# The set of first-pass routing rounds over which the expert-weight conversion to fp16 high and low parts is spread

A Trainium2 kernel in raw Bass, reviewed for correctness before it was run.

## The reference

~~~python
import numpy as np
import jax
import jax.numpy as jnp
def _softmax(x, axis=-1):
    return jax.nn.softmax(x, axis=axis)
def _gelu(x):
    return jax.nn.gelu(x, approximate=True)
def _silu(x):
    return jax.nn.silu(x)
def _sigmoid(x):
    return jax.nn.sigmoid(x)
def _layernorm(x, axis=-1, eps=1e-05):
    m = jnp.mean(x, axis=axis, keepdims=True)
    v = jnp.var(x, axis=axis, keepdims=True)
    return (x - m) / jnp.sqrt(v + eps)
def _scatter_add(tgt, idx, src, axis=0):
    return tgt.at[idx].add(src)
def _segment_sum(src, seg, n):
    return jax.ops.segment_sum(src, seg, n)
kernel_name = 'mk_macaron_d1_jaxref_r4_77af8a'
def setup_inputs(seed: int=0):
    np.random.seed(seed)
    _w = jnp.asarray
    def _L0_attn_setup():
        import jax, jax.numpy as jnp
        import numpy as np
        import math
        B, S, HID = (2, 1000, 256)
        H, W, STRIDE = (16, 128, 64)
        D = HID // H
        key = jax.random.key(seed)
        ks = jax.random.split(key, 10)
        std = 0.02
        inp = {'hidden_states': jax.random.normal(ks[0], (B, S, HID), dtype=jnp.float32), 'Wq': jax.random.normal(ks[1], (HID, HID), dtype=jnp.float32) * std, 'bq': jnp.zeros((HID,), dtype=jnp.float32), 'Wk': jax.random.normal(ks[2], (HID, HID), dtype=jnp.float32) * std, 'bk': jnp.zeros((HID,), dtype=jnp.float32), 'Wv': jax.random.normal(ks[3], (HID, HID), dtype=jnp.float32) * std, 'bv': jnp.zeros((HID,), dtype=jnp.float32), 'Wo': jax.random.normal(ks[4], (HID, HID), dtype=jnp.float32) * std, 'bo': jnp.zeros((HID,), dtype=jnp.float32), 'pos_bias': jax.random.normal(ks[5], (H, W, W), dtype=jnp.float32) * std}
        return inp
    _L0_attn_in = _L0_attn_setup()
    def _L0_ffn_setup():
        import jax, jax.numpy as jnp
        import numpy as np
        D_MODEL = 256
        FFN_DIM = 512
        NUM_EXPERTS = 8
        NUM_GROUPS = 4
        EXPERTS_PER_GROUP = NUM_EXPERTS // NUM_GROUPS
        TOP_K = 2
        GROUPS_TOP_K = 1
        EPS = 1e-09
        def _topk_normalized(scores, k):
            vals, idx = jax.lax.top_k(scores, k)
            vals = vals / (jnp.sum(vals, axis=-1, keepdims=True) + EPS)
            return (vals, idx)
        key = jax.random.key(seed)
        ks = jax.random.split(key, 6)
        B, S = (2, 256)
        x = jax.random.normal(ks[0], (B, S, D_MODEL), dtype=jnp.float32)
        sd = 0.02
        macro_w = jax.random.normal(ks[1], (D_MODEL, NUM_GROUPS), dtype=jnp.float32) * sd
        micro_w = jax.random.normal(ks[2], (NUM_GROUPS, D_MODEL, EXPERTS_PER_GROUP), dtype=jnp.float32) * sd
        gate_w = jax.random.normal(ks[3], (NUM_EXPERTS, D_MODEL, FFN_DIM), dtype=jnp.float32) * sd
        up_w = jax.random.normal(ks[4], (NUM_EXPERTS, D_MODEL, FFN_DIM), dtype=jnp.float32) * sd
        down_w = jax.random.normal(ks[5], (NUM_EXPERTS, FFN_DIM, D_MODEL), dtype=jnp.float32) * sd
        return {'x': x, 'macro_w': macro_w, 'micro_w': micro_w, 'gate_w': gate_w, 'up_w': up_w, 'down_w': down_w}
    _L0_ffn_in = _L0_ffn_setup()
    _d = {'L0_attn_hidden_states': _L0_attn_in['hidden_states'], 'L0_attn_Wq': _L0_attn_in['Wq'], 'L0_attn_bq': _L0_attn_in['bq'], 'L0_attn_Wk': _L0_attn_in['Wk'], 'L0_attn_bk': _L0_attn_in['bk'], 'L0_attn_Wv': _L0_attn_in['Wv'], 'L0_attn_bv': _L0_attn_in['bv'], 'L0_attn_Wo': _L0_attn_in['Wo'], 'L0_attn_bo': _L0_attn_in['bo'], 'L0_attn_pos_bias': _L0_attn_in['pos_bias'], 'L0_ffn_macro_w': _L0_ffn_in['macro_w'], 'L0_ffn_micro_w': _L0_ffn_in['micro_w'], 'L0_ffn_gate_w': _L0_ffn_in['gate_w'], 'L0_ffn_up_w': _L0_ffn_in['up_w'], 'L0_ffn_down_w': _L0_ffn_in['down_w']}
    _x0 = _d['L0_attn_hidden_states']
    _d['L0_attn_hidden_states'] = jax.random.normal(jax.random.fold_in(jax.random.key(seed), 1), (8, 512, 256), dtype=_x0.dtype)
    del _x0
    return _d
def reference(L0_attn_hidden_states, L0_attn_Wq, L0_attn_bq, L0_attn_Wk, L0_attn_bk, L0_attn_Wv, L0_attn_bv, L0_attn_Wo, L0_attn_bo, L0_attn_pos_bias, L0_ffn_macro_w, L0_ffn_micro_w, L0_ffn_gate_w, L0_ffn_up_w, L0_ffn_down_w):
    def _L0_attn_ref(hidden_states, Wq, bq, Wk, bk, Wv, bv, Wo, bo, pos_bias):
        import jax, jax.numpy as jnp
        import numpy as np
        import math
        B, S, HID = (2, 1000, 256)
        H, W, STRIDE = (16, 128, 64)
        D = HID // H
        Bb, Ss, Hid = hidden_states.shape
        scale = 1.0 / math.sqrt(D)
        def split_heads(x):
            return x.reshape(Bb, Ss, H, D).transpose(0, 2, 1, 3)
        q = split_heads(hidden_states @ Wq + bq)
        k = split_heads(hidden_states @ Wk + bk)
        v = split_heads(hidden_states @ Wv + bv)
        n_win = (Ss - W) // STRIDE + 1
        starts = jnp.arange(n_win) * STRIDE
        idx = starts[:, None] + jnp.arange(W)
        qw = q[:, :, idx]
        kw = k[:, :, idx]
        vw = v[:, :, idx]
        scores = jnp.einsum('bhnqd,bhnkd->bhnqk', qw, kw) * scale + pos_bias[None, :, None]
        probs = jax.nn.softmax(scores, axis=-1)
        ow = jnp.einsum('bhnqk,bhnkd->bhnqd', probs, vw)
        flat = idx.reshape(-1)
        merged = jnp.zeros((Bb, H, Ss, D), dtype=ow.dtype).at[:, :, flat].add(ow.reshape(Bb, H, -1, D))
        counts = jnp.zeros((Ss,), dtype=jnp.float32).at[flat].add(1.0)
        ls = Ss - W
        qt, kt, vt = (q[:, :, ls:], k[:, :, ls:], v[:, :, ls:])
        st = jnp.einsum('bhqd,bhkd->bhqk', qt, kt) * scale + pos_bias[None]
        ot = jnp.einsum('bhqk,bhkd->bhqd', jax.nn.softmax(st, axis=-1), vt)
        merged = merged.at[:, :, ls:].add(ot)
        counts = counts.at[ls:].add(1.0)
        merged = merged / jnp.clip(counts, 1.0, None)[None, None, :, None]
        ctx = merged.transpose(0, 2, 1, 3).reshape(Bb, Ss, Hid)
        return ctx @ Wo + bo
    def _L0_ffn_ref(x, macro_w, micro_w, gate_w, up_w, down_w):
        import jax, jax.numpy as jnp
        import numpy as np
        D_MODEL = 256
        FFN_DIM = 512
        NUM_EXPERTS = 8
        NUM_GROUPS = 4
        EXPERTS_PER_GROUP = NUM_EXPERTS // NUM_GROUPS
        TOP_K = 2
        GROUPS_TOP_K = 1
        EPS = 1e-09
        def _topk_normalized(scores, k):
            vals, idx = jax.lax.top_k(scores, k)
            vals = vals / (jnp.sum(vals, axis=-1, keepdims=True) + EPS)
            return (vals, idx)
        B, S, D = x.shape
        T = B * S
        xf = x.reshape(T, D)
        macro_scores = jax.nn.sigmoid(xf @ macro_w)
        mv, mi = _topk_normalized(macro_scores, GROUPS_TOP_K)
        macro_full = jnp.sum(jax.nn.one_hot(mi, NUM_GROUPS, dtype=xf.dtype) * mv[..., None], axis=1)
        micro_scores = jax.nn.sigmoid(jnp.einsum('td,gde->tge', xf, micro_w))
        uv, ui = _topk_normalized(micro_scores, TOP_K)
        micro_full = jnp.sum(jax.nn.one_hot(ui, EXPERTS_PER_GROUP, dtype=xf.dtype) * uv[..., None], axis=2)
        w = (macro_full[:, :, None] * micro_full).reshape(T, NUM_EXPERTS)
        gate = jax.nn.silu(jnp.einsum('td,edf->tef', xf, gate_w))
        up = jnp.einsum('td,edf->tef', xf, up_w)
        h = gate * up
        out = jnp.einsum('te,tef,efd->td', w, h, down_w)
        return out.reshape(B, S, D)
    x = L0_attn_hidden_states
    x = x + 0.5 * _L0_ffn_ref(_layernorm(x, axis=-1), L0_ffn_macro_w, L0_ffn_micro_w, L0_ffn_gate_w, L0_ffn_up_w, L0_ffn_down_w)
    x = x + _L0_attn_ref(_layernorm(x, axis=-1), L0_attn_Wq, L0_attn_bq, L0_attn_Wk, L0_attn_bk, L0_attn_Wv, L0_attn_bv, L0_attn_Wo, L0_attn_bo, L0_attn_pos_bias)
    x = x + 0.5 * _L0_ffn_ref(_layernorm(x, axis=-1), L0_ffn_macro_w, L0_ffn_micro_w, L0_ffn_gate_w, L0_ffn_up_w, L0_ffn_down_w)
    return x
_drawn_inputs = setup_inputs
def setup_inputs(seed=0):
    import zlib
    import numpy as np
    out = dict(_drawn_inputs(seed))
    spreads = {'L0_attn_bq': (0.0, 0.8),
     'L0_attn_bk': (0.0, 0.8),
     'L0_attn_bv': (0.0, 0.1),
     'L0_attn_bo': (0.0, 0.1)}
    factors = {'L0_attn_Wq': 8.0,
     'L0_attn_Wk': 8.0,
     'L0_attn_Wv': 6.928,
     'L0_attn_pos_bias': 8.0,
     'L0_ffn_macro_w': 3.918,
     'L0_ffn_micro_w': 8.0,
     'L0_ffn_gate_w': 3.431,
     'L0_ffn_up_w': 3.39,
     'L0_ffn_down_w': 3.387}
    for name, (base, spread) in spreads.items():
        noise = np.random.default_rng([zlib.crc32(name.encode()), seed]).standard_normal(out[name].shape)
        drawn = base * np.exp(spread * noise) if base else spread * noise
        out[name] = jnp.asarray(drawn.astype(out[name].dtype))
    for name, factor in factors.items():
        out[name] = (out[name] * factor).astype(out[name].dtype)
    return out
~~~

## The kernel before

This version passed the check below.

Parts that the change does not touch are left out, as marked.

~~~python
import concourse.bass as bass
from concourse import mybir
from contextlib import ExitStack
F32 = mybir.dt.float32
I32 = mybir.dt.int32
F16 = mybir.dt.float16
ALU = mybir.AluOpType
ACT = mybir.ActivationFunctionType
AX = mybir.AxisListType
P = 128
B, S, D = 8, 512, 256
T = B * S
NT = T // P
TB = S // P
DC = D // P
F = 512
FC = F // P
G, E = 4, 2
NEXP = G * E
NS = NT + G - 1
NR = G + NEXP
C_W, C_MEAN, C_RSTD, C_TOK, RW = D, D + 2, D + 3, D + 4, D + 5
CAP = T + P
SPARE = G * CAP
H, HD = 16, 16
W, STRIDE = 128, 64
NWIN = (S - W) // STRIDE + 1
HQ = 4
NQ = H // HQ
UNITS = NWIN * NQ
HS = 2 * HD
NB = 4
HC = P // HD
LN_EPS = 1e-5
TOPK_EPS = 1e-9
BIG = 3.0e38
CH = DC * F
NGU = 2 * NEXP
NMAT = NGU + NEXP
AHEAD = 2
X_SCALE = 2.0 ** 11
W_SCALE = 2.0 ** 14
H_SCALE = 2.0 ** 15 / (X_SCALE * W_SCALE * (2 * D) ** 2)
WMIN = 1e-12
EXPONENT = 0x7F800000
SCALE_STEPS = 7
LOOK = (3,4)
SPLIT = (5,6,7)
OPEN = 1
NORM_STEPS, ROUTE_STEPS, TABLE_STEPS = 3, 21, 18
CONSTS = 6 + 2 * G + 3 + 3
V_BANK = (6, 6, 7, 6)
NPROJ = 2 * DC + TB
ATTN_LOADS = 9
SHIFTS = 2
def macaron_kernel(nc, x_in, Wq, bq, Wk, bk, Wv, bv, Wo, bo, pos_bias, macro_w, micro_w, gate_w, up_w, down_w, out):
    ctx = ExitStack()
    with ctx:
        def sb(name, shape, dt=F32):
            return ctx.enter_context(nc.sbuf_tensor(name, shape, dt))
        def sem(name):
            return ctx.enter_context(nc.semaphore(name))
        sorted_rows = nc.dram_tensor("sorted_rows", [SPARE + P, RW], F32, kind="Internal").ap()
        saved = nc.dram_tensor("saved", [NGU, P, 2 * CH], F16, kind="Internal").ap()
        mid = nc.dram_tensor("mid", [T + (G + 1) * P, D], F32, kind="Internal").ap()
        w_all = sb("w_all", [P, (NMAT + AHEAD) * CH])
        w16 = w_all[:, :].bitcast(F16)
        gu16 = w16[:, 0:NGU * 2 * CH].rearrange("p (e w h c f) -> p e w h c f", e=NEXP, w=2, h=2, c=DC)
        d16 = w16[:, NGU * 2 * CH:NMAT * 2 * CH].rearrange("p (e h c n) -> p e h c n", e=NEXP, h=2, c=FC)
        def w32(k):
            return w_all[:, (k + AHEAD) * CH:(k + AHEAD + 1) * CH]
        def w_part(k, h):
            return w16[:, (2 * k + h) * CH:(2 * k + h + 1) * CH]
        big = sb("big", [P, NS * RW])
        tiles = big[:, :].rearrange("p (t r) -> p t r", r=RW)
        tiles_i = big[:, :].bitcast(I32).rearrange("p (t r) -> p t r", r=RW)
        km = big[:, 0:H * S].rearrange("p (h s) -> p h s", h=H)
        ident = sb("ident", [P, P])
        tri = sb("tri", [P, P])
        ones = sb("ones", [P, P])
        mhalf = sb("mhalf", [P, TB])
        gweight = sb("gweight", [P, G])
        gcap = sb("gcap", [P, G])
        part_no = sb("part_no", [P, 1])
        tile_no = sb("tile_no", [P, NS])
        token_no = sb("token_no", [P, NT], I32)
        pads = sb("pads", [P, G + 1, RW])
        pads_i = pads[:].bitcast(I32)
        wr = sb("wr", [P, DC, NR])
        stage = sb("stage", [P, TB, RW])
        stage_i = stage[:].bitcast(I32)
        def rows_in(r, v):
            return v[:, bass.ds(r * TB, TB), :] if type(r) is not int else v[:, r * TB:(r + 1) * TB, :]
        stats = sb("stats", [P, TB, 6])
        ln_t = sb("ln_t", [P, 6, TB])
        mean_b = sb("mean_b", [P, TB])
        xa = sb("xa", [P, TB, D])
        xnt = sb("xnt", [P, DC, S])
        ex = sb("ex", [P, TB, NR])
        sg = sb("sg", [P, TB, NR])
        best = sb("best", [P, TB])
        eq = sb("eq", [P, TB, G])
        eqw = sb("eqw", [P, TB, G])
        first = sb("first", [P, TB])
        oh = sb("oh", [P, TB, G])
        seen = sb("seen", [P, TB + 1, G])
        picked = sb("picked", [P, TB, G, E])
        u01 = sb("u01", [P, TB, E])
        rs4 = sb("rs4", [P, 4, TB])
        place = sb("place", [P, TB, G])
        posf = sb("posf", [P, TB])
        pos = sb("pos", [P, B + 1, TB], I32)
        tot_i = sb("tot_i", [P, 2, G], I32)
        need = sb("need", [P, G])
        base = sb("base", [P, G + 1])
        jump = sb("jump", [P, G])
        padf = sb("padf", [P, G])
        pad_pos = sb("pad_pos", [P, G], I32)
        tt = sb("tt", [P, 4, NS])
        tile_group = sb("tile_group", [P, NS], I32)
        tile_start = sb("tile_start", [P, NS], I32)
        xn = sb("xn", [P, D])
        xt = sb("xt", [P, 2, DC, P], F16)
        sl = sb("sl", [P, E, F])
        hb = sb("hb", [P, E, F])
        ht = sb("ht", [P, E, 2, F], F16)
        ew = sb("ew", [P, E])
        wmax = sb("wmax", [P, NMAT])
        wm = sb("wm", [P, 3])
        wmt = sb("wmt", [3, 4])
        w_pow = sb("w_pow", [P, 3])
        w_inv = sb("w_inv", [P, 3])
        w_scale = sb("w_scale", [P, 3])
        back = sb("back", [P, 3])
        yt = sb("yt", [P, D])
        yidx = sb("yidx", [P, 1], I32)
        at = [0]
        def part(*shape):
            n = 1
            for k in shape:
                n *= k
            v = w_all[:, at[0]:at[0] + n]
            at[0] += n
            names = "abcd"[:len(shape)]
            if len(shape) > 1:
                v = v.rearrange(f"p ({' '.join(names)}) -> p {' '.join(names)}",
                                **{c: k for c, k in zip(names, shape)})
            return v
        nbias = part(H, W)
        wq_s, wk_s, wv_s = part(DC, D), part(DC, D), part(DC, D)
        bv_s = part(D)
        xb = part(TB, D)
        kt = part(DC, S)
        sbias = part(NB, HQ, W)
        prob = w_all[:, NMAT * CH:(NMAT + AHEAD) * CH].rearrange("p (u h k) -> p u h k", u=NB, h=HQ)
        qt = (part(DC, S), sb("qt1", [P, DC, S])[:])
        va = (part(NWIN, H, HS), sb("va1", [P, NWIN, H, HS])[:])
        pt_s = part(2, HQ * W)
        nmax = part(NB, HQ)
        rsum = part(2, H)
        rinv = part(H)
        rexp = part(H, HD)
        vsum = part(DC * W)
        qkb = part(3, DC)
        inv_count = part(NWIN)
        wo_s, bo_s = part(DC, D), part(D)
        assert NGU * CH >= at[0] and at[0] - DC * D - D >= NGU * CH * (G - 1) // G
        ct = sb("ct", [P, 2, DC, W])
        ctxt = (sb("ctxt0", [P, DC, S]), sb("ctxt1", [P, DC, S]))
        bank = [ctx.enter_context(nc.psum_tensor(f"bank{i}", [P, 512], F32)) for i in range(8)]
        xnt_r = sl
        const_made, spare_written = sem("const_made"), sem("spare_written")
        x_loaded = [sem("x_loaded0"), sem("x_loaded1")]
        wr_loaded, w_loaded, w_reloaded = sem("wr_loaded"), sem("w_loaded"), sem("w_reloaded")
        norm_step, var_ready, rstd_ready = sem("norm_step"), sem("var_ready"), sem("rstd_ready")
        xa_ready, xnt_psum, xnt_ready = sem("xa_ready"), sem("xnt_psum"), sem("xnt_ready")
        logits_done, ex_ready, route_step = sem("logits_done"), sem("ex_ready"), sem("route_step")
        oh_ready, rank_done, pos_ready = sem("oh_ready"), sem("rank_done"), sem("pos_ready")
        scattered = [sem("scattered1"), sem("scattered2")]
        totals_done, table_step, tables_ready, pads_scattered = (sem("totals_done"), sem("table_step"),
                                                                 sem("tables_ready"), sem("pads_scattered"))
        xs_loaded, xn_ready, xt_psum = sem("xs_loaded"), sem("xn_ready"), sem("xt_psum")
        xt_high, xt_ready, ew_ready = sem("xt_high"), sem("xt_ready"), sem("ew_ready")
        wmax_found, wmax_turned, wmax_diag, wmax_spread = (sem("wmax_found"), sem("wmax_turned"), sem("wmax_diag"),
                                                           sem("wmax_spread"))
        scale_step, scales_ready, w_high, w_low, w_saved = (sem("scale_step"), sem("scales_ready"), sem("w_high"),
                                                            sem("w_low"), sem("w_saved"))
        gu_done, silu_done, h_ready = sem("gu_done"), sem("silu_done"), sem("h_ready")
        ht_psum, ht_high, ht_ready = sem("ht_psum"), sem("ht_high"), sem("ht_ready")
        d_done, y_ready, y_scattered, y_free = sem("d_done"), sem("y_ready"), sem("y_scattered"), sem("y_free")
        aw_loaded, apads_made, nbias_ready, qb_ready, icount_made = (
            sem("aw_loaded"), sem("apads_made"), sem("nbias_ready"), sem("qb_ready"), sem("icount_made"))
        xb_loaded, res_loaded = sem("xb_loaded"), sem("res_loaded")
        proj_done, k_ready, q_ready, v_ready = sem("proj_done"), sem("k_ready"), sem("q_ready"), sem("v_ready")
        km_loaded = [sem("km_loaded0"), sem("km_loaded1")]
        s_done, sb_ready, p_ready = sem("s_done"), sem("sb_ready"), sem("p_ready")
        pt_psum, pt_ready, pv_done = sem("pt_psum"), sem("pt_ready"), sem("pv_done")
        rinv_ready, rexp_ready, rb_done, vsum_ready, ct_ready = (
            sem("rinv_ready"), sem("rexp_ready"), sem("rb_done"), sem("vsum_ready"), sem("ct_ready"))
        va_shifted, res_biased = sem("va_shifted"), sem("res_biased")
        stage_free, km_zero = sem("stage_free"), sem("km_zero")
        ctx_zero, acc_done, o_done, res_ready = sem("ctx_zero"), sem("acc_done"), sem("o_done"), sem("res_ready")
        batch_open, unit_open, scatter_open = sem("batch_open"), sem("unit_open"), sem("scatter_open")
        def prep_use(b):
            return b * 2 + (B - 2) if type(b) is not int or b > 1 else B + b
        def route_use(b):
            return b * 2 + (B + 3) if type(b) is not int or b < B - 2 else 2 * B + b
        def flat(v):
            return v.rearrange("p a d -> p (a d)")
        SIDE = {0: ("stats0",),
                1: ("stats1",),
                3: ("norm0",),
                4: ("norm1",),
                5: ("o0",),
                6: ("o1", "add0"),
                7: ("o2", "add1"),
                8: ("o3", "add2"),
                9: ("add3",),
                10: ("turn_prep", "copy_prep", "r_stats0"),
                11: ("r_stats1",),
                12: ("k0", "copy_k0"),
                13: ("k1", "r_norm0", "copy_k1"),
                14: ("r_norm1",),
                16: ("turn_route",),
                17: ("copy_route",),
                19: ("logits", "q0", "copy_q0"),
                20: ("q1", "copy_q1"),
                21: ("choose0",),
                22: ("choose1", "v0"),
                23: ("rank", "copy_v0"),
                24: ("choose2", "v1"),
                25: ("choose3", "place", "copy_v1"),
                26: ("v2",),
                27: ("v3", "copy_v2", "copy_v3")}
        SIDE_LAST = {5: ("o0",), 6: ("o1", "add0"), 7: ("o2", "add1"), 8: ("o3", "add2"), 9: ("add3",), 10: ("r_stats0",),
                     11: ("r_stats1",), 13: ("r_norm0",), 14: ("r_norm1",), 15: ("turn_route",), 16: ("copy_route",),
                     18: ("logits",), 19: ("choose0",), 20: ("choose1",), 21: ("rank", "choose2"),
                     22: ("choose3", "place")}
        PREP = ("stats0", "stats1", "norm0", "norm1", "turn_prep", "copy_prep", "k0", "k1", "copy_k0",
                "copy_k1", "q0", "q1", "copy_q0", "copy_q1", "v0", "v1", "v2", "v3",
                "copy_v0", "copy_v1", "copy_v2", "copy_v3")
        def steps(u, first_, last):
            return [s for s in (SIDE_LAST if last else SIDE).get(u, ()) if not (last if s in PREP else first_)]
        def ahead(b, u, last):
            if u + 2 < UNITS:
                return b, u + 2
            return None if last else (b + 1, u + 2 - UNITS)
        def two_by_two(eng, batch):
# ... lines 249 to 255 left out
        def beside(r):
            of = LOOK if r in LOOK else SPLIT
            n = NMAT // len(of)
            k = of.index(r) * n
# ... lines 260 to 475 left out
        def _(act):
# ... lines 477 to 522 left out
            copy_xnt(0)
            with act.Fori(0, SPLIT[0]) as r:
                exp_logits(r, bank[2])
                copy_xnt(r + 1)
            act.wait_ge(scales_ready, 1)
            for r in SPLIT:
                now, later = beside(r)
                for k in now:
# ... lines 531 to 593 left out
        def _(pe):
# ... lines 595 to 689 left out
            turn_batch(0)
            with pe.Fori(0, SPLIT[0]) as r:
                logits(r, r, bank[2])
                turn_batch(r + 1)
# ... lines 694 to 697 left out
            nc.tensor.matmul(bank[5][:, 0:3], ones[0:3, :], wmt[:, 1:4], start=True, stop=True).then_inc(wmax_spread, 1)
            with pe.Fori(SPLIT[0], B - 1) as r:
                logits(r, r, bank[2])
                turn_batch(r + 1)
# ... lines 702 to 848 left out
        def _(dve):
# ... lines 850 to 1079 left out
            scales()
            for r in SPLIT:
                route(r, came(r + 1), low)
            tables(0, bank[2])
# ... lines 1084 to 1195 left out
_INS = ['L0_attn_hidden_states', 'L0_attn_Wq', 'L0_attn_bq', 'L0_attn_Wk', 'L0_attn_bk', 'L0_attn_Wv', 'L0_attn_bv',
        'L0_attn_Wo', 'L0_attn_bo', 'L0_attn_pos_bias', 'L0_ffn_macro_w', 'L0_ffn_micro_w', 'L0_ffn_gate_w',
        'L0_ffn_up_w', 'L0_ffn_down_w']
def kernel(**inputs):
# ... lines 1200 to 1205 left out
    for name in _INS:
        a = _np.ascontiguousarray(inputs[name])
        arrays[f"in_{name}"] = a
        args.append(nc.dram_tensor(f"in_{name}", a.shape, _mybir.dt.from_np(a.dtype), kind="ExternalInput").ap())
    args.append(nc.dram_tensor("out_0", (T + (G + 1) * P, D), F32, kind="ExternalOutput").ap())
# ... lines 1211 to 1214 left out
~~~

## The change

The kernel converts its 24 expert matrices into scaled fp16 high and low parts while the first routing pass runs over the eight batches. The change spreads that conversion over two rounds instead of three, so `beside` hands each round twelve matrices rather than eight. The range search in `LOOK` already works in two rounds of twelve, and the conversion now follows the same pattern. The aim is to finish the conversion earlier and leave the end of the first routing pass free of it.

~~~diff
--- before.py
+++ after.py
@@ -44,9 +44,9 @@
 WMIN = 1e-12
 EXPONENT = 0x7F800000
 SCALE_STEPS = 7
 LOOK = (3,4)
-SPLIT = (5,6,7)
+SPLIT = (5,6)
 OPEN = 1
 NORM_STEPS, ROUTE_STEPS, TABLE_STEPS = 3, 21, 18
 CONSTS = 6 + 2 * G + 3 + 3
 V_BANK = (6, 6, 7, 6)
~~~

## The check

The check is the build for the chip, then a run in the instruction-level simulator with its race detector on. The run must end, and the outputs must be finite and agree with the reference within bounds. The ways it can end:

A. it passes
B. a data race: two accesses to the same memory (SBUF, PSUM or DRAM) that nothing orders, a PSUM bank conflict among them
C. a semaphore race: a wait that different increments can meet, or an increment or clear that is not ordered with a wait and can change what the wait sees
D. deadlock or hang: instructions wait on each other for ever, whether the build finds the cycle, the simulator stops, or the run times out
E. NaN or inf turns up in an output or on the way
F. wrong values: finite, but they differ from the reference by more than the check allows
G. a read of memory that was never written or still holds another tile's data, or an access out of bounds
H. the build refuses the kernel: no space, an operand or instruction that the hardware rules do not allow, or a check of the builder such as low-precision accumulation
I. the chip stops the program with an error

## The review, before the run

**What the constant controls.** `SPLIT` is used in two ways. `SPLIT[0]` is the upper bound of the plain loops on ACT and PE, and it stays 5. The tuple itself is iterated on ACT (`for r in SPLIT:`) and on DVE (`for r in SPLIT: route(r, came(r+1), low)`). Its length also sets the share in `n = NMAT // len(of)`.

**Share of matrices.** NMAT = 2·8 + 8 = 24, so n goes from 8 to 12. `of.index(r) * n` gives starts 0 and 12, and all 24 matrices are covered without a remainder. `LOOK` already exercises n = 12, so the arithmetic of `beside` is safe.

**In-place conversion.** `w32(k)` sits at column (k+2)·CH and the two fp16 parts of matrix k fill fp32 columns k·CH to (k+1)·CH. Writing parts k therefore destroys the fp32 source of matrix k−2. ACT and DVE must stay within that distance through `w_high` and `w_low`. The order of k is unchanged and both engines share the same rounds. The waits themselves are not shown, so some doubt remains.

**Rounds per engine (B = 8, rounds 0 to 7).**

- PE: `turn_batch(0)`, then `pe.Fori(0, SPLIT[0])` covers logits 0–4 and turns 1–5. `pe.Fori(SPLIT[0], B - 1)` covers logits 5, 6 and turns 6, 7. Its upper bound is `B - 1`, not the tuple, so round 7's logits and rank must follow the loop as before. PE still runs eight rounds.
- ACT: `act.Fori(0, SPLIT[0])` covers `exp_logits` 0–4 and `copy_xnt` 1–5. The tuple loop now gives rounds 5 and 6 only. Previously it also gave round 7.
- DVE: the earlier code handles rounds up to 4, then `scales()`, then the tuple loop, then immediately `tables(0, bank[2])`. These lines are adjacent, so no place remains for `route(7, ...)`. The old kernel routed round 7 inside this loop; the new one never does in this pass.

The tuple is thus more than a work-sharing list: it is also the list of the remaining routing rounds. Dropping 7 from it drops a whole batch from the first routing pass on DVE, and apparently on ACT.

**Consequence for the semaphores.** Route 7 is what tells PE that the one-hot choice of batch 7 exists (`oh_ready`) and tells the scatter side that its positions exist (`pos_ready`). Assuming one announcement per round, each stops at 7 where the unchanged consumers expect 8. `route_step` also loses the 21 increments of `ROUTE_STEPS`.

PE issues logits 7 and should then stop before rank 7 on the eighth `oh_ready`. The group totals must include batch 7, so PE's total matmul and `totals_done` come after that point. DVE has already entered `tables(0, bank[2])`, whose input is that total in `bank[2]`, and waits for `totals_done`. PE waits for DVE and DVE waits for PE. The scatter queue waits for the last positions, and ACT waits for the expert phase, which cannot start without the tables.

**Could something else be reported first?**

- Wrong values or NaN would need the kernel to go on with batch 7 unrouted. That requires the totals to be produced without round 7's `oh_ready`, which PE's unchanged round count argues against.
- An unwritten read of `oh` for batch 7 is held off by the same wait, and `ex` and `oh` hold round 6 data anyway.
- A race could come from the denser conversion in rounds 5 and 6, or from `bank[2]` being taken by logits 7 and then by the totals. DVE would read the bank only after `totals_done`.
- No shape, allocation, operand or dtype changes, so a build refusal is unlikely.

**Least trusted place:** the DVE sequence `for r in SPLIT: route(...)` followed by `tables(0, bank[2])`, against PE's loop bounded by `B - 1`.

Chances: A 1%, B 2%, C 2%, D 91%, E 1%, F 1%, G 1%, H 1%, I 0%.

Forecast: D.

## The result

The version deadlocked.

~~~text
DeadlockException: Deadlock detected!
simulate(): machine quiescent with 34 timeline(s) still parked — deadlock:
  core 0 I-1109: parked on SemWait { wait: SyncWait { sync_type: semaphore, id: 127, ant_name: Some("xt_psum"), wait_mode: sem_ge_imm, wait_value: Some(2), wait_reg: None }, receive_overhead_ns: 8 }
  core 0 I-1111: parked on DeviceAcquire { device: Engine { engine: Activation, component: WAIT_STAGE }, role: OTHER, parts: DeviceParts { mask: 65535, mode: 0 } }
  core 0 I-1113: parked on DeviceAcquire { device: Engine { engine: Activation, component: WAIT_STAGE }, role: OTHER, parts: DeviceParts { mask: 65535, mode: 0 } }
  core 0 I-1115: parked on DeviceAcquire { device: Engine { engine: Activation, component: WAIT_STAGE }, role: OTHER, parts: DeviceParts { mask: 65535, mode: 0 } }
  core 0 I-1117: parked on DeviceAcquire { device: Engine { engine: Activation, component: WAIT_STAGE }, role: OTHER, parts: DeviceParts { mask: 65535, mode: 0 } }
  core 0 I-1119: parked on DeviceAcquire { device: Engine { engine: Activation, component: WAIT_STAGE }, role: OTHER, parts: DeviceParts { mask: 65535, mode: 0 } }
  core 0 I-131: parked on SemWait { wait: SyncWait { sync_type: semaphore, id: 123, ant_name: Some("tables_ready"), wait_mode: sem_ge_imm, wait_value: Some(1), wait_reg: None }, receive_overhead_ns: 0 }
  core 0 I-2412: parked on DeviceAcquire { device: Engine { engine: PE, component: WAIT_STAGE }, role: OTHER, parts: DeviceParts { mask: 65535, mode: 0 } }
  core 0 I-2412: parked on SemWait { wait: SyncWait { sync_type: semaphore, id: 116, ant_name: Some("oh_ready"), wait_mode: sem_ge_imm, wait_value: Some(8), wait_reg: None }, receive_overhead_ns: 29 }
  core 0 I-2413: parked on DeviceAcquire { device: Engine { engine: PE, component: WAIT_STAGE }, role: OTHER, parts: DeviceParts { mask: 65535, mode: 0 } }
  core 0 I-2414: parked on DeviceAcquire { device: Engine { engine: PE, component: WAIT_STAGE }, role: OTHER, parts: DeviceParts { mask: 65535, mode: 0 } }
  core 0 I-2417: parked on DeviceAcquire { device: Engine { engine: PE, component: WAIT_STAGE }, role: OTHER, parts: DeviceParts { mask: 65535, mode: 0 } }
  core 0 I-636: parked on SemWait { wait: SyncWait { sync_type: semaphore, id: 118, ant_name: Some("pos_ready"), wait_mode: sem_ge_imm, wait_value: Some(8), wait_reg: None }, receive_overhead_ns: 8 }
  core 0 I-7032: parked on SemWait { wait: SyncWait { sync_type: semaphore, id: 121, ant_name: Some("totals_done"), wait_mode: sem_ge_imm, wait_value: Some(1), wait_reg: None }, receive_overhead_ns: 7 }
[cut]
~~~

## The repair

A later version passed the same check. Against the failing version:

~~~diff
--- before.py
+++ after.py
@@ -38,20 +38,20 @@
 NGU = 2 * NEXP
 NMAT = NGU + NEXP
 AHEAD = 2
 X_SCALE = 2.0 ** 11
 W_SCALE = 2.0 ** 14
 H_SCALE = 2.0 ** 15 / (X_SCALE * W_SCALE * (2 * D) ** 2)
 WMIN = 1e-12
 EXPONENT = 0x7F800000
 SCALE_STEPS = 7
-LOOK = (3,4)
-SPLIT = (5,6)
+LOOK = (4, 5)
+SPLIT = (6, 7)
 OPEN = 1
 NORM_STEPS, ROUTE_STEPS, TABLE_STEPS = 3, 21, 18
 CONSTS = 6 + 2 * G + 3 + 3
 V_BANK = (6, 6, 7, 6)
 NPROJ = 2 * DC + TB
 ATTN_LOADS = 9
 SHIFTS = 2
 def macaron_kernel(nc, x_in, Wq, bq, Wk, bk, Wv, bv, Wo, bo, pos_bias, macro_w, micro_w, gate_w, up_w, down_w, out):
     ctx = ExitStack()
~~~

## Why

**The fault.** `SPLIT` does two jobs. Its length sets how many matrices each round converts, through `n = NMAT // len(of)`. Its members are also the last routing rounds of the first pass, because DVE runs `for r in SPLIT:` with `route(r, came(r + 1), low)`, and ACT has its own `for r in SPLIT:`. With `SPLIT = (5,6)` the share rises from 8 to 12 of the 24 matrices, which divides evenly. But round 7 of B = 8 is no longer in the tuple.

PE does not iterate the tuple. Its loops `pe.Fori(0, SPLIT[0])` and `pe.Fori(SPLIT[0], B - 1)` still run rounds 0–4 and 5–6. The code after them still expects an eighth batch.

**Code order.**

- DVE runs rounds up to 4, `scales()`, `route(5, ...)` and `route(6, ...)`, then `tables(0, bank[2])`. No `route(7, ...)` stands between. Any later `oh_ready` from DVE comes after the tables.
- PE comes out of its second loop and reaches a wait for the last batch's choice. The totals that `tables` reads come after that wait. Those lines are left out above, but the parked values agree with this order.

**The message.** With one increment per routed batch, `oh_ready` stops at 7.

- I-2412, on PE, is parked on `oh_ready` with `wait_value: Some(8)`, and I-2413, I-2414 and I-2417 queue behind it at the PE wait stage.
- I-7032 is parked on `totals_done` with `wait_value: Some(1)`. By its semaphore this is the DVE table step.

So PE waits at I-2412 for an increment that DVE can only make after I-7032. DVE waits at I-7032 for an increment that PE can only make after I-2412.

The other printed waits follow. I-636 wants `pos_ready` at 8, and a route that never ran gives no eighth. I-131 wants `tables_ready`. I-1109, with Activation instructions queued behind it, wants `xt_psum` at 2, which belongs to the expert phase. ACT has gone on to that phase; its loops as printed give it no round 7.

**The repair.** `SPLIT = (6, 7)` is the line that restores the missing round. The tuple ends at B − 1 again, so DVE routes batch 7 before the tables and ACT handles round 7. The plain loops that end at `SPLIT[0]` now cover rounds 0–5. PE's second loop runs round 6 only, with `turn_batch(7)`. Eight rounds are announced for eight waited on, so this is a cure. It keeps two rounds of twelve matrices.

`LOOK = (4, 5)` does not touch the missing round 7. It keeps the range search immediately before `SPLIT`, as it was with (3,4) and (5,6,7). If DVE's earlier rounds are bounded by `LOOK` rather than by `SPLIT[0]`, leaving it at (3,4) would leave round 5 unrouted on DVE. Those lines are left out, and `LOOK = (3,4)` with `SPLIT = (6, 7)` was not run. The other known good setting is the earlier `SPLIT = (5,6,7)`, which passed.

**Not settled.** The message is cut after 14 of the 34 parked timelines. It names no engine for I-7032, I-636 or I-131. How far PE got with round 7's logits cannot be read off. The exact place where the totals are issued is inferred.

## On a chip

Yes: the engines have separate instruction streams and meet only at semaphores, so these waits would stay unmet and the run would end in a timeout. The Trainium skill's "Debugging Trainium Hangs" names an unsatisfiable set of semaphore waits as a cause of kernel hangs; the version was not run on a chip.

## The review in hindsight

The review named the fault and chose the right letter. The deciding step was to list the rounds for each engine and see that PE's second loop is bounded by `B - 1`, while DVE iterates the tuple and then goes straight into `tables(0, bank[2])`. From this it concluded that the tuple is "also the list of the remaining routing rounds".

It then predicted the two waits that close the cycle: PE before rank 7 on the eighth `oh_ready`, and DVE on `totals_done`. The message shows `oh_ready` at 8 and `totals_done` at 1. The stalled scatter positions (`pos_ready` at 8) and ACT held in the expert phase (`xt_psum`) were foreseen too.

It set the conversion arithmetic aside for a sound reason, since 24 divides by two and `LOOK` already used shares of twelve. It marked one announcement per round as an assumption, and the waits for 8 fit it.

## What to carry to other kernels

When a constant tuple is shortened, find every use: its length may set a share of work while its members are loop trips that other engines count on. Write out the rounds each engine runs, from the plain loops, the tuple and any round handled outside a loop together, and check that all engines run the same rounds, with none skipped and the same last one. A loop bounded by the batch count on one engine and by the tuple on another is a place where an increment can go missing, and a wait that needs it then hangs.
